# A change to a kernel

A Trainium2 kernel in raw Bass. Each change is traced through the code before it is run; then its result is given, and at the end why.

## The inputs

From the reference program:

~~~python
kernel_name = 'mk_macaron_d2_jaxref_r8_7416b0'
~~~

The reference program's inputs, by name, type and shape:

~~~text
L0_attn_x: float32 [4, 1024, 128]
L0_attn_Wq: float32 [128, 128]
L0_attn_bq: float32 [128]
L0_attn_Wk: float32 [128, 128]
L0_attn_bk: float32 [128]
L0_attn_Wv: float32 [128, 128]
L0_attn_bv: float32 [128]
L0_attn_Wo: float32 [128, 128]
L0_attn_bo: float32 [128]
L0_attn_projection: float32 [16, 32, 8]
L0_ffn_expert_sel: float32 [32, 128]
L0_ffn_keys: float32 [32, 128, 64]
L0_ffn_values: float32 [32, 64, 128]
L1_attn_P_q: float32 [16, 128, 64]
L1_attn_P_k: float32 [16, 128, 64]
L1_attn_P_v: float32 [16, 128, 64]
L1_attn_P_o: float32 [16, 128, 64]
L1_ffn_Wg: float32 [128, 8]
L1_ffn_W1: float32 [8, 128, 512]
L1_ffn_b1: float32 [8, 512]
L1_ffn_W2: float32 [8, 512, 128]
L1_ffn_b2: float32 [8, 128]
~~~

## The kernel

This version passes the check below. Parts that the changes do not touch are left out, as marked.

~~~python
from contextlib import ExitStack
from dataclasses import dataclass
from typing import Callable
import concourse.bass as bass
from concourse import mybir
F32 = mybir.dt.float32
F32R = mybir.dt.float32r
BF16 = mybir.dt.bfloat16
I32 = mybir.dt.int32
U32 = mybir.dt.uint32
ALU = mybir.AluOpType
ACT = mybir.ActivationFunctionType
AX = mybir.AxisListType
P = 128
BATCH, SEQ = 4, 1024
T = BATCH * SEQ
NT = T // P
BT = 4
BLK = BT * P
NB = T // BLK
LN_EPS = 1e-5
E0, F0, TOP0 = 32, 64, 4
NF0 = E0 * F0 // P
H0, HD0, FEAT0 = 16, 8, 32
NCH = H0 * FEAT0 // P
HPC = P // FEAT0
KVW = HPC * HD0
YAT_EPS, NORM_EPS, DEN_MIN = 0.1, 1e-8, 1e-6
E1, F1 = 8, 512
NF1 = E1 * F1 // P
# ... lines 31 to 43 left out
REGION = T + BLK
ROWS = E1 * REGION + BLK
# ... lines 46 to 76 left out
def build(nc, I, out):
    top = ExitStack()
    def sb(name, shape, dt, stack=top):
        return stack.enter_context(nc.sbuf_tensor(name, shape, dt))
    held = []
    free = []
    def sem(name):
        if free:
            return free.pop()
        held.append(nc.alloc_semaphore(name))
        return held[-1]
# ... lines 88 to 90 left out
    w32_mem = ExitStack()
    w32 = sb("w32", [P, 4, 2048], F32, w32_mem)
    w32_mem.close()
    wreg = sb("wreg", [P, 4, 2048], F32R)
    r = sb("r", [P, 2, BLK], F32)
    hg = sb("hg", [P, 2, BLK], F32)
    raw_mem = ExitStack()
    raw_all = sb("raw_all", [P, 4, H1 * DK], F32, raw_mem)
    raw_q, raw_k, raw_v, raw_o = (raw_all[:, k, :] for k in range(4))
    raw_mem.close()
    raw_flat = raw_all[:].rearrange("p a n -> p (a n)")
    HID = 5
    hidden = raw_flat[:, 0:HID * BLK].rearrange("p (s n) -> p s n", n=BLK)
    row_even = raw_flat[:, 4 * H1 * DK - 2 * BT * ROW:].rearrange("p (t c w) -> p t c w", t=BT, c=2)
    hh = sb("hh", [P, SLOTS, BLK], F32R)
    hl = sb("hl", [P, SLOTS, BLK], F32R)
    later_mem = ExitStack()
    later = sb("later", [P, T], F32, later_mem)
    later_mem.close()
    spare_sets_room = sb("spare_sets_room", [P, T], F32R)
    gate = sb("gate", [P, NT, 32], F32)
    ident = sb("ident", [P, P], F32)
    before = sb("before", [P, P], BF16)
# ... lines 114 to 117 left out
    sel32 = sb("sel32", [P, E0], F32)
    wg_centred = sb("wg_centred", [P, E1], F32)
    ln_eps = sb("ln_eps", [P, 1], F32)
    bias_of = sb("bias_of", [P, E1, F1 // P + 1], F32)
# ... lines 122 to 127 left out
    bias_now = sb("bias_now", [P, YSLOTS, F1 // P + 1], F32)
# ... lines 129 to 136 left out
    psum = top.enter_context(nc.psum_tensor("psum", [P, 8, BLK], F32))
    def bank(k):
        return psum[:, k, :]
    def tiles(k):
        return psum[:, k, :].rearrange("p (t d) -> p t d", t=BT)
    def blk(i, n=BLK):
        return bass.ds(i * n, n)
# ... lines 144 to 154 left out
    def ln_step(e, i, k, step, xn_ready, nt=BT):
# ... lines 156 to 173 left out
        elif k == LN_STEPS - 1:
            for t in range(nt):
                last = e.tensor_scalar(xn[:, t, :], x[:, bass.ds(i * nt + t, 1), :].rearrange("p a d -> p (a d)"),
                                       mv[:, t, 0:1], rs[:, t:t + 1], ALU.subtract, ALU.mult)
# ... lines 178 to 206 left out
    def split_dve(dve, S):
        def low(i):
            dve.wait_ge(S["xh_done"], i + 1)
            dve.tensor_tensor(xl[:, blk(i)], bank(i % 2), xh[:, blk(i)].bitcast(F32), ALU.subtract
                              ).then_inc(S["xl_done"], 1)
        for i in range(NB):
            if i >= 2:
                dve.wait_ge(S["xT_done"], i - 1)
            for t in range(BT):
                at = i * BT + t
                last = dve.tensor_scalar(ed[:, i % 2, t, :], x[:, at, :], aggr[:, at, 0:1], y_all[:, at:at + 1],
                                         ALU.subtract, ALU.mult)
            last.then_inc(S["xn_ready"], 1)
            if i >= 1:
                low(i - 1)
        low(NB - 1)
    def split_pe(pe, S, beside=None):
# ... lines 224 to 235 left out
    scope = ExitStack()
    w0 = sb("w0", [P, 2, 3, P], F32R, scope)
    wo0 = sb("wo0", [P, P], F32, scope)
    bcol = sb("bcol", [P, 3], F32, scope)
    bo_all = sb("bo_all", [P, P], F32, scope)
    headones = sb("headones", [P, P], F32, scope)
    m32 = sb("m32", [P, KVW], F32, scope)
    mask4 = sb("mask4", [P, HPC], F32, scope)
    ones32 = sb("ones32", [P, P], F32, scope)
    wkp, wqp = (sb(n, [P, 2, NCH * P], F32R, scope) for n in ("wkp", "wqp"))
    kv_bias = sb("kv_bias", [P, 2 * P], F32, scope)
    neg_bp = sb("neg_bp", [P, NCH * P], F32, scope)
    bp_rows, bp_cols = sb("bp_rows", [P, P], F32, scope), sb("bp_cols", [P, NCH], F32, scope)
    setup_mem = ExitStack()
    rawU = sb("rawU", [P, E0, F0], F32, setup_mem)
    rawD = sb("rawD", [P, NF0, P], F32, setup_mem)
    rawS = sb("rawS", [E0, P], F32, setup_mem)
    rawG = sb("rawG", [P, E1], F32, setup_mem)
    rawB1 = sb("rawB1", [NF1, P], F32, setup_mem)
    rawB2 = sb("rawB2", [E1, P], F32, setup_mem)
    rawA = sb("rawA", [P, 3, P], F32, setup_mem)
    rawP = sb("rawP", [P, NCH, HD0], F32, setup_mem)
# ... lines 258 to 264 stand in the diff
    flat_sums = sb("flat_sums", [P, 2], F32, scope)
    k_sum, k_root, rn = (sb(n, [P, BT * H0], F32, scope) for n in ("k_sum", "k_root", "rn"))
    q_norm, q_den, q_num = sb("q_norm", [P, 2, BLK], F32, scope), sb("q_den", [P, BLK], F32, scope), sb("q_num", [P, BLK], F32, scope)
    scope.close()
    turned_w, b_cols, pbd = raw_flat[:, 0:2 * P], raw_flat[:, 2 * P:3 * P], raw_flat[:, BLK:2 * BLK]
    raw_fold = raw_flat[:, 2 * BLK:4 * BLK].rearrange("p (k n) -> p k n", k=2)
    m_up = sb("m_up", [P, 2, NF1 * P], F32R)
# ... lines 272 to 277 stand in the diff
    o_dn = w32[:, 1, 0:NV]
    def dealt(w):
        return w.rearrange("p (j k e) -> p j k e", j=NF0, e=E0)
    def setup():
        XL = 4
        x_load, w_load, p_load = [sem(f"x_load{k}") for k in range(XL)], sem("w_load"), sem("p_load")
        s_load, u_load, d_load = sem("s_load"), sem("u_load"), sem("d_load")
        consts, fixed, cast = sem("consts"), sem("fixed"), sem("cast")
        s_turned, s_set, tr_done, a_hi = sem("s_turned"), sem("s_set"), sem("tr_done"), sem("a_hi")
        wp_done, wp_out, folded, fold_out, fold_raw = (sem(n) for n in ("wp_done", "wp_out", "folded", "fold_out", "fold_raw"))
        names = ("measured", "step", "set", "xn_ready", "xT_done", "xT_out", "xh_done", "filled", "logit_done", "gate_in", "max_done",
                 "top_set", "rest_set", "gate_set", "rest_done", "folds_out", "raw_read", "xT_read")
        S = {n: sem("op_" + n) for n in names}
        zeroed = sem("zeroed")
# ... lines 292 to 297 left out
        weights = ((dealt(f_uph), dealt(f_upl), rawU[:].rearrange("p e (j k) -> p j k e", j=NF0)),
                   (f_dnh.rearrange("p (j d) -> p j d", j=NF0), f_dnl.rearrange("p (j d) -> p j d", j=NF0), rawD[:]),
                   (w0[:, 0], w0[:, 1], rawA[:]))
        def sync(sp):
            for k in range(XL):
                some = blk(k, NT // XL)
                sp.dma_start(x[:, some, :], x_in[:, some, :]).then_inc(x_load[k], 16)
                if k == 0:
                    sp.dma_start(rawP[:], I["L0_attn_projection"].rearrange("(c h) f d -> (h f) c d", c=NCH)
# ... lines 307 to 309 left out
            values = I["L0_ffn_values"].rearrange("e (j k) d -> k e j d", j=NF0)
            for k in range(P // E0):
                sp.dma_start(rawD[k * E0:(k + 1) * E0], values[k]).then_inc(d_load, 16)
            sp.dma_start(rawG[:], I["L1_ffn_Wg"]).then_inc(w_load, 16)
            sp.dma_start(rawB1[:], I["L1_ffn_b1"].rearrange("e (q p) -> (e q) p", p=P)).then_inc(w_load, 16)
            sp.dma_start(rawB2[:], I["L1_ffn_b2"]).then_inc(w_load, 16)
            for k, n in enumerate("qkv"):
                sp.dma_start(rawA[:, k, :], I["L0_attn_W" + n]).then_inc(w_load, 16)
                sp.dma_start(bcol[:, k:k + 1], I["L0_attn_b" + n].rearrange("(p a) -> p a", a=1)).then_inc(w_load, 16)
            for k, n in enumerate("kv"):
                sp.dma_start(kv_bias[:, k * P:(k + 1) * P], I["L0_attn_b" + n].rearrange("(a p) -> a p", a=1).to_broadcast([P, P])
                             ).then_inc(w_load, 16)
            sp.dma_start(wo0[:], I["L0_attn_Wo"]).then_inc(w_load, 16)
            sp.dma_start(bo_all[:], I["L0_attn_bo"].rearrange("(a p) -> a p", a=1).to_broadcast([P, P])).then_inc(w_load, 16)
        def gpsimd(pool):
# ... lines 325 to 360 left out
            select(v, [[-FEAT0, HPC], [0, HD0]], 0, 1, ALU.is_ge, 0.0)
            select(v, [[FEAT0, HPC], [0, HD0]], FEAT0 - 1, -1, ALU.is_ge, 0.0)
            then(pool.memset(ones32[:], 1.0))
            pool.wait_ge(p_load, 16)
            for c in range(NCH):
                then(pool.tensor_copy(bigP[:, c], rawP[:, c:c + 1, :].to_broadcast([P, H0, HD0])))
                select(bigP[:, c], [[-FEAT0, H0], [0, HD0]], FEAT0 * HPC * c, 1, ALU.is_ge, 0.0)
                select(bigP[:, c], [[FEAT0, H0], [0, HD0]], FEAT0 - 1 - FEAT0 * HPC * c, -1, ALU.is_ge, 0.0)
            pool.tensor_copy(iota[0:1, 0:1], iota[0:1, 0:1]).then_inc(consts, 1)
            def low(i):
                pool.wait_ge(S["xT_out"], i + 1)
                pool.wait_ge(S["xh_done"], i + 1)
                pool.tensor_tensor(xl[:, blk(i)], xT[:, blk(i)], xh[:, blk(i)].bitcast(F32), ALU.subtract).then_inc(S["xT_read"], 1)
            def rest_of(k, part, parts):
                hi, lo, w = weights[k]
                pool.wait_ge(cast, k + 1)
                step = w.shape[1] // parts
                some = slice(part * step, (part + 1) * step)
                return pool.tensor_tensor(lo[:, some], w[:, some], hi[:, some].bitcast(F32), ALU.subtract)
            for i in range(NB):
                low(i)
# ... lines 382 to 386 left out
            for k, w in enumerate((wkp, wqp)):
                pool.wait_ge(fold_raw, k + 1)
                pool.wait_ge(fold_out, k + 1)
                pool.tensor_tensor(w[:, 1], raw_fold[:, k, :], w[:, 0].bitcast(F32), ALU.subtract).then_inc(S["raw_read"], 1)
        def tensor(pe):
# ... lines 392 to 397 left out
            def logits_of(i):
                pe.wait_ge(S["xT_out"], i + 1)
                wait_past(pe, S["gate_in"], i - 1)
                for t in range(BT):
                    last = pe.matmul(bank(B_L[i % 2])[:, t * E0:(t + 1) * E0], xT[:, blk(i * BT + t, P)], sel32[:],
                                     start=True, stop=True)
                last.then_inc(S["logit_done"], 1)
            def small_ones():
                pe.wait_ge(w_load, 16 * NLOAD)
                pe.wait_ge(consts, 2)
                pe.wait_ge(s_set, 1)
                for c in range(NCH):
# ... lines 410 to 416 left out
                pe.matmul(bank(B_M)[:, BLK // 2:BLK // 2 + E1], mean_of[:], rawG[:], start=True, stop=True).then_inc(tr_done, 1)
            def fold(k):
# ... lines 419 to 423 left out
                else:
                    pe.wait_ge(fold_out, 1)
                    for c in range(NCH):
# ... lines 427 to 430 left out
            pe.transpose(bank(B_P)[:, 0:E0], rawS[:], ident[0:E0, 0:E0]).then_inc(s_turned, 1)
# ... lines 432 to 442 left out
        def scalar(act):
# ... lines 444 to 455 left out
            def squash(i):
                act.wait_ge(S["logit_done"], i + 1)
                wait_past(act, S["gate_set"], i - ROOMS + 1)
                act.activation(gtok[i % ROOMS][:, :, 0:E0], bank(B_L[i % 2])[:, 0:P].rearrange("p (t e) -> p t e", t=BT), ACT.Sigmoid
                               ).then_inc(S["gate_in"], 1)
            def round_weights(k, load, count):
                hi, lo, w = weights[k]
                act.wait_ge(load, 16 * count)
                act.activation(hi, w, ACT.Copy).then_inc(cast, 1)
            def little_ones():
# ... lines 466 to 470 left out
                act.activation(bias_of[:, :, 0:F1 // P], bank(B_M)[:, 0:NF1].rearrange("p (e q) -> p e q", e=E1), ACT.Copy)
                act.activation(bias_of[:, :, F1 // P], bank(B_M)[:, NF1:NF1 + E1], ACT.Copy).then_inc(a_hi, 1)
            def fold(k):
# ... lines 474 to 478 left out
                elif k == 2:
                    act.activation(neg_bp[:], bank(B_P), ACT.Copy, scale=-1.0)
                    for c in range(NCH):
                        mine = slice(c * KVW, (c + 1) * KVW)
                        act.activation(bp_rows[mine, :], bank(B_P)[mine, c * P:(c + 1) * P], ACT.Copy)
                        act.activation(mask4[mine, :], headones[mine, :].rearrange("p (h d) -> p h d", d=HD0)
                                       [:, c * HPC:(c + 1) * HPC, 0], ACT.Copy)
                else:
                    act.activation(bp_cols[:], bank(B_V)[:, 0:NCH], ACT.Copy).then_inc(S["folds_out"], 1)
            act.wait_ge(s_turned, 1)
            act.activation(sel32[:], bank(B_P)[:, 0:E0], ACT.Copy).then_inc(s_set, 1)
            for i in range(NB + 2):
# ... lines 491 to 498 left out
                if i == 5:
                    round_weights(1, d_load, P // E0)
                if i == 6:
                    round_weights(2, w_load, NLOAD)
# ... lines 503 to 506 left out
        def choose(dve, k, parts=(0, 1, 2)):
            if 0 in parts:
                dve.wait_ge(S["gate_in"], k + 1)
# ... lines 510 to 515 left out
        def vector(dve):
# ... lines 517 to 530 left out
            for a in range(ROOMS):
                last = dve.memset(gtok[a][:, :, E0:], FILL)
# ... lines 533 to 546 left out
            dve.tensor_tensor(wg_centred[:], rawG[:], bank(B_M)[:, BLK // 2:BLK // 2 + E1], ALU.subtract)
        return Stage(S, tensor, scalar, vector, gpsimd, sync), late_dve
    top8 = sb("top8", [P, BT, 8], F32)
    GW = E0 + 8 - TOP0
# ... lines 551 to 556 left out
    def wait_past(e, semaphore, count):
        if not isinstance(count, int) or count > 0:
            e.wait_ge(semaphore, count)
# ... lines 560 to 563 left out
    def choose_gates(dve, k, S, gtok, left, wide, parts=(0, 1, 2)):
        if 0 in parts:
            apart(dve, spare_v)
            for t in range(BT):
                last = dve.max(top8[:, t, :], gtok[:, t, 0:E0])
            last.then_inc(S["max_done"], 1)
        if 1 in parts:
            dve.wait_ge(S["max_done"], k + 1)
            dve.memset(top8[:, :, TOP0:], FILL).then_inc(S["top_set"], 1)
            dve.wait_ge(S["top_set"], k + 1)
# ... lines 574 to 576 left out
            last.then_inc(S["rest_set"], 1)
        if 2 in parts:
            dve.wait_ge(S["rest_set"], k + 1)
            four = [BT, P // E0, E0]
            dve.tensor_tensor(wide.rearrange("p (t c e) -> p t c e", t=BT, c=P // E0),
                              gtok[:, :, 0:E0].unsqueeze(2).to_broadcast([P] + four),
                              left[:, :, 0:E0].unsqueeze(2).to_broadcast([P] + four), ALU.subtract).then_inc(S["gate_set"], 1)
    m16 = sb("m16", [P, 2 * E1, NT], BF16)
    eq, rest = (sb(n, [P, BT, E1], F32) for n in ("eq", "rest"))
# ... lines 586 to 608 left out
    def choose_step(dve, i, k, S, found):
# ... lines 610 to 631 left out
        elif k == 1:
            last = dve.tensor_tensor(below, raw, wide(most), ALU.subtract)
# ... lines 634 to 639 left out
        elif k == 5:
            last = dve.scalar_tensor_tensor(rest[:], m1, -3e38, below, ALU.mult, ALU.add)
        elif k == 6:
            last = dve.tensor_reduce(most[:], rest[:], AX.X, ALU.max)
        elif k == 7:
            last = dve.tensor_tensor(eq[:], rest[:], wide(most), ALU.is_equal)
# ... lines 646 to 650 left out
        elif k == 12:
            last = dve.tensor_tensor(shift[:], taken[:], before_e, ALU.subtract)
# ... lines 653 to 704 left out
    def experts(dve, S):
# ... lines 706 to 725 left out
        then(dve.tensor_tensor(first_of, shifted, first_of, ALU.subtract))
# ... lines 727 to 732 left out
    def positions(dve, S):
# ... lines 734 to 743 left out
        then(dve.tensor_tensor(both, ends[:, 1:], ends[:, 0:2 * E1], ALU.subtract))
        then(dve.tensor_scalar(adj[:, 0:E1], base[:, 0:E1], -1.0, None, ALU.mult))
        then(dve.tensor_tensor(adj[:, E1:], both[:, 0:E1], base[:, E1:], ALU.subtract))
# ... lines 747 to 772 left out
    def blank_rows(sp, blanked):
        with sp.Fori(0, ROWS // BLK) as k:
            sp.dma_start(rows[blk(k), :].rearrange("(t p) w -> p t w", p=P),
                         blank[:].unsqueeze(1).to_broadcast([P, BT, ROW])).then_inc(blanked, 16)
        sp.wait_ge(blanked, 16 * (ROWS // BLK))
    PAIRS = H1 // 2
    B_O = (4, 7)
    def heads_sems():
        return {n: sem("heads_" + n) for n in ("q_load", "k_load", "v_load", "o_load", "q_scaled", "q_hi", "k_hi", "v_hi",
# ... lines 782 to 801 left out
        act.activation(raw_q, raw_q, ACT.Copy, scale=-LOGIT_SCALE).then_inc(H["q_scaled"], 1)
# ... lines 803 to 806 left out
    def heads_low(dve, H):
        dve.wait_ge(H["k_hi"], 1)
        dve.tensor_tensor(k_l, raw_k, k_h.bitcast(F32), ALU.subtract)
        dve.wait_ge(H["q_hi"], 1)
        dve.tensor_tensor(q_l, raw_q, q_h.bitcast(F32), ALU.subtract)
        dve.wait_ge(H["v_hi"], 1)
        dve.tensor_tensor(v_lo, v_in, v_hi.bitcast(F32), ALU.subtract)
    def heads_deal(act, H):
        act.wait_ge(H["o_load"], 16)
        act.activation(dealt_o.rearrange("p (j k h) -> p j k h", j=NF2, h=H1),
                       raw_o.rearrange("p (h j k) -> p j k h", h=H1, j=NF2), ACT.Copy).then_inc(H["o_dealt"], 1)
    def heads_turned(act, H):
        for k in range(2):
# ... lines 820 to 843 stand in the diff
                 "back_done", "added", "xn_ready", "xT_done", "xh_done", "xl_done", "step", "blanked"]
        S = {n: sem(f"{ph}_{n}") for n in names}
        B_UP, B_G, B_OUT, B_BACK, B_XT = (0, 1, 3), 2, (4, 7), 5, 6
        GATES_AT = nf - 3
        kept = [hg[:, 0, :], hg[:, 1, :], m_dn[:, 1, 0:BLK].bitcast(F32)]
        RATE = 2
        AT_EVAC, AT_BACK, AT_ADD = nf + LAG, nf + LAG + 3, nf + LAG + 4
        AT_LN = AT_ADD + 1
        AT_XT = AT_LN + (LN_STEPS + RATE - 1) // RATE + 2 * (nf == NF0)
# ... lines 853 to 861 left out
        def col(w, j):
            return w[:, j * P:(j + 1) * P]
# ... lines 864 to 893 left out
        def next_low(dve, i):
            dve.wait_ge(S["xh_done"], i + 1)
            dve.tensor_tensor(xl[:, blk(i)], bank(B_XT), xh[:, blk(i)].bitcast(F32),
                              ALU.subtract).then_inc(S["xl_done"], 1)
# ... lines 898 to 908 left out
        def tensor(pe):
            def up_product(i, j, at, odd):
# ... lines 911 to 915 left out
                product3(pe, bank(B_UP[n % len(B_UP)]), col(up[0], j), col(up[1], j), i).then_inc(S["up_done"], 1)
            def gates_of(i):
                if i == 0:
                    pe.wait_ge(ahead["gate_in"], NB)
                wait_past(pe, S["g_copied"], i)
                pe.wait_ge(ahead["gate_set"], i + 1)
                spread_gates(pe, bank(B_G), later[:, blk(i)]).then_inc(S["g_done"], 1)
            def down_product(i, j, at, odd):
                n = i * nf + j
                s = j % SLOTS
                dst = bank(B_OUT[odd])
# ... lines 927 to 932 left out
                pe.matmul(dst, col(dn[1], j), hh[:, s, :], start=(j == 0), stop=False)
                pe.matmul(dst, col(dn[0], j), hl[:, s, :], start=False, stop=False)
                last = pe.matmul(dst, col(dn[0], j), hh[:, s, :], start=False,
                                 stop=(j == nf - 1))
                last.then_inc(S["dn_done"], 1)
# ... lines 938 to 961 left out
        def scalar(act):
# ... lines 963 to 966 left out
            def high(i, j, first):
                n = i * nf + j
                act.wait_ge(S["hg_done"], n + 1)
                if not first or j >= SLOTS:
                    act.wait_ge(S["dn_done"], n - SLOTS + 1)
                if n == 2:
                    act.wait_ge(ahead["raw_read"], 2)
                act.activation(hh[:, j % SLOTS, :], kept[n % len(kept)], ACT.Copy).then_inc(S["hi_done"], 1)
            def evacuate(i, odd, first):
                act.wait_ge(S["dn_done"], nf * i + nf)
                if not first:
                    act.wait_ge(S["back_done"], i)
                act.activation(oT, bank(B_OUT[odd]), ACT.Copy, scale=scale).then_inc(S["oT_ready"], 1)
            copy_gates(0)
            def one_block(i, at, odd, live=True):
                for j in range(nf):
                    if live:
                        high(i, j, at == 0)
# ... lines 985 to 991 left out
        def vector(dve):
            def apply_gate(i, j, at, odd):
# ... lines 994 to 997 left out
                if n >= len(kept):
                    wait_low(dve, *divmod(n - len(kept), nf))
                dve.scalar_tensor_tensor(kept[n % len(kept)], bank(B_UP[n % len(B_UP)]), 0.0, r[:, i % 2, :], ALU.max, ALU.mult
                                         ).then_inc(S["hg_done"], 1)
            def low(i, j, at):
                n = i * nf + j
                dve.wait_ge(S["hi_done"], n + 1)
                if at >= 1 or j >= SLOTS:
                    dve.wait_ge(S["dn_done"], n - SLOTS + 1)
                dve.tensor_tensor(hl[:, j % SLOTS, :], kept[n % len(kept)], hh[:, j % SLOTS, :].bitcast(F32),
                                  ALU.subtract).then_inc(S["lo_dve"], 1)
            def one_block(i, at, odd, live=True):
                for j in range(nf):
                    if live:
                        apply_gate(i, j, at, odd)
                        if j >= 1 and by_dve(j - 1):
                            low(i, j - 1, at)
# ... lines 1015 to 1026 left out
        def gpsimd(pool):
            def low(i, j, first):
                n = i * nf + j
                pool.wait_ge(S["hi_done"], n + 1)
                if not first or j >= SLOTS:
                    pool.wait_ge(S["dn_done"], n - SLOTS + 1)
                pool.tensor_tensor(hl[:, j % SLOTS, :], kept[n % len(kept)], hh[:, j % SLOTS, :].bitcast(F32),
                                   ALU.subtract).then_inc(S["lo_pool"], 1)
            def one_block(i, at, odd, live=True):
                for j in range(nf):
                    if live and not by_dve(j):
                        low(i, j, at == 0)
# ... lines 1039 to 1041 left out
            blank_rows(sp, S["blanked"])
        return Stage(S, tensor, scalar, vector, gpsimd, sync), Beside(late_pe, late_act, late_dve)
    def sort_sems(ph, first):
        names = ("up_done", "g_done", "g_copied", "hid_done", "dn_done", "oT_ready", "back_done", "added", "step", "root", "scaled",
                 "xT_done", "xT_copied", "logit_done", "r_init", "pick_step", "place_step", "counted", "filled", "tagged", "spaced", "all_counted",
                 "end_step", "logits_scaled", "pos_step", "listed", "sorted", "exp_done")
# ... lines 1048 to 1054 stand in the diff
    def first_gates(S):
        rooms, left = choice_rooms()
        gtok = rooms[0]
        def route(pe, dst):
            for t in range(BT):
                last = pe.matmul(dst[:, t * E0:(t + 1) * E0], later[:, blk(t, P)], sel32[:], start=True, stop=True)
            last.then_inc(S["routed"], 1)
        def squash(act, src):
            act.wait_ge(S["routed"], 1)
            act.activation(gtok[:, :, 0:E0], src[:, 0:P].rearrange("p (t e) -> p t e", t=BT), ACT.Sigmoid).then_inc(S["gate_in"], 1)
        def choose(dve, parts):
            if 0 in parts:
                dve.wait_ge(S["gate_in"], 1)
            choose_gates(dve, 0, S, gtok, left, gate_sets[:, 0], parts)
        def spread(pe, dst):
            pe.wait_ge(S["gate_set"], 1)
# ... lines 1071 to 1075 left out
    def sorted_ffn(S, nf, up, dn, relu, scale, first=False, ahead=None, closing=None, weights=None, used=()):
        H, M = (heads_sems(), moe_sems()) if first else (None, None)
# ... lines 1078 to 1080 left out
        B_UP, B_G, B_OUT, B_TURN, B_R = (0, 1, 2), 3, (4, 7), 5, 6
# ... lines 1082 to 1085 left out
        LATE = nf < NF0
# ... lines 1087 to 1095 left out
            return [k] if j == place % nf and 0 <= k < NB else []
        def last_apart(i, j, place, last):
            return ([k for k in blocks_at(i, j, place) if k < NB - 1] +
                    [k for k in blocks_at(i, j, last) if k == NB - 1])
        def behind(i, j):
            n = i * nf + j - BEHIND
# ... lines 1102 to 1107 stand in the diff
                    pe.wait_ge(ahead["xl_done"], i + 1)
                wait_past(pe, S["xT_copied"], i - 1)
                for t in range(BT):
                    last = pe.matmul(bank(B_TURN)[:, t * E0:(t + 1) * E0], later[:, blk(i * BT + t, P)], sel32[:], start=True, stop=True)
                last.then_inc(S["routed"], 1)
            def gates_of(i):
                wait_past(pe, S["g_copied"], i)
                if first:
                    pe.wait_ge(S["gate_set"], i + 1)
# ... lines 1117 to 1121 left out
            def up_product(i, j):
                n = i * nf + j
                wait_past(pe, S["hid_done"], n - len(B_UP) + 1)
                if first and j == 0 and i < 2:
                    pe.wait_ge(ahead["xl_done"], 1 if i == 0 else NB)
                product3(pe, bank(B_UP[n % len(B_UP)]), col(up[0], j), col(up[1], j), i).then_inc(S["up_done"], 1)
            def down_product(i, j):
                n = i * nf + j
                if j == 0:
# ... lines 1131 to 1137 stand in the diff
                pe.wait_ge(S["oT_ready"], k + 1)
                wait_past(pe, S["xT_copied"], k)
                if first:
                    pe.wait_ge(S["gate_in"], min(k + 2, NB))
                for t in range(BT):
                    last = pe.transpose(tiles(B_TURN)[:, t, :], oT[:, t * P:(t + 1) * P], ident[:])
# ... lines 1144 to 1188 left out
            pe.wait_ge(S["hid_done"], NB * nf)
            pe.wait_ge(S["g_copied"], NB)
            count_all(pe, S)
        def scalar(act):
            def copy_gates(i):
                act.wait_ge(S["g_done"], i + 1)
                wait_past(act, S["hid_done"], (i - 1) * nf)
                act.activation(hg[:, 1 - i % 2, :], bank(B_G), ACT.Copy).then_inc(S["g_copied"], 1)
            def evacuate(k):
                act.wait_ge(S["dn_done"], nf * (k + 1))
                wait_past(act, S["back_done"], k)
                act.activation(oT, bank(B_OUT[k % 2]), ACT.Copy, scale=scale).then_inc(S["oT_ready"], 1)
# ... lines 1201 to 1204 left out
            def squash(i):
                act.wait_ge(S["routed"], i + 1)
                wait_past(act, S["gate_set"], i)
                act.activation(gtok[:, :, 0:E0], bank(B_TURN)[:, 0:P].rearrange("p (t e) -> p t e", t=BT), ACT.Sigmoid
                               ).then_inc(S["gate_in"], 1)
            def widen_gates(i):
                act.wait_ge(ahead["p_set"], i // (NB // BATCH) + 1)
                if i == 0:
                    act.wait_ge(ahead["multiplied"], PAIRS * BATCH)
                wait_past(act, S["g_done"], i - 1)
# ... lines 1215 to 1226 stand in the diff
                        widen_gates(i + 1)
                    if first and j == MOE_AT and i == 0:
                        act.wait_ge(ahead["added"], NB)
                    if first and j == MOE_AT and i < E1:
                        moe_high(act, M, i)
# ... lines 1232 to 1244 left out
            if first:
                act.wait_ge(M["split"], E1)
                act.wait_ge(S["gate_set"], NB)
# ... lines 1248 to 1254 left out
        def vector(dve):
            def apply_gates(i, j):
# ... lines 1257 to 1259 left out
                    dve.wait_ge(S["g_copied"], i + 1)
                wait_past(dve, S["dn_done"], n - HID + 1)
                raw, gates_now, out = bank(B_UP[n % len(B_UP)]), hg[:, 1 - i % 2, :], hidden[:, n % HID, :]
                if relu:
                    last = dve.scalar_tensor_tensor(out, raw, 0.0, gates_now, ALU.max, ALU.mult)
# ... lines 1265 to 1270 stand in the diff
                dve.tensor_tensor(xb, xb, tiles(B_TURN), ALU.add).then_inc(S["added"], 1)
            dve.tensor_scalar(taken[:], iota[:, 0:E1], float(REGION), None, ALU.mult).then_inc(S["r_init"], 1)
            dve.memset(run[:, 0:1], 0.0).then_inc(S["r_init"], 1)
            dve.wait_ge(S["r_init"], 2)
            def choose(i, parts=(0, 1, 2)):
                if 0 in parts:
                    dve.wait_ge(S["gate_in"], i + 1)
                    wait_past(dve, S["step"], NORMS * (i - 1))
                    if i == 1:
                        dve.wait_ge(ahead["step"], NORMS * NB)
                choose_gates(dve, i, S, gtok, left, gate_sets[:, i % 2], parts)
            if first:
                dve.memset(gtok[:, :, E0:], FILL).then_inc(S["cleared"], 1)
                dve.wait_ge(S["cleared"], 1)
            for i in range(PERIODS):
# ... lines 1286 to 1291 stand in the diff
                        for n in range(COUNT_AT, CHOOSE):
                            choose_step(dve, k, n, S, bank(B_R))
                    for part, at in enumerate(CHOICE):
                        if first and j == at and i < NB - 1:
                            choose(i + 1, (part,))
                    for n in range(COUNT_AT):
# ... lines 1298 to 1310 left out
        def gpsimd(pool):
            def paced(k, m):
                return min(nf * (k + 1) + PLACE + 2 + m * nf // 8, NB * nf)
            if first:
                moe_low(pool, M, 0)
            else:
                pool.wait_ge(ahead["blanked"], 16 * (ROWS // BLK))
            for k in range(NB):
                if first and k + 1 < E1:
                    moe_low(pool, M, k + 1)
# ... lines 1321 to 1327 left out
        def sync(sp):
            if first:
                moe_load(sp, M)
                sp.wait_ge(S["dn_done"], NB * nf)
# ... lines 1332 to 1334 left out
    UNROLL = SEQ // BLK
    KVN = P + 1 + HPC
# ... lines 1337 to 1373 left out
    feat_k = [raw_flat[:, 0:BT * NCH * KVN].rearrange("p (t c w) -> p t c w", t=BT, c=NCH), feat_odd[:]]
    inv_at = BT * NCH * KVN
    k_inv = [raw_flat[:, inv_at + a * BLK:inv_at + (a + 1) * BLK].rearrange("p (t c w) -> p t c w", t=BT, c=NCH) for a in range(2)]
    k_sq = raw_flat[:, inv_at + 2 * BLK:inv_at + 3 * BLK]
    def linear_kv(ahead, late):
        names = ("kv_done", "f_done", "biased", "squared", "reduced", "rooted", "n_set", "inv", "spread", "scaled", "f_ready", "cleared",
                 "sums_done", "fin_step", "y_ready", "turned", "kept", "summed", "ks_read", "w_load")
        S = {n: sem(f"a0_{n}") for n in names}
# ... lines 1382 to 1390 left out
        def heads_of(i, lo, hi):
            return feat_k[i % 2][:, :, :, lo:hi].rearrange("p t c w -> p (t c) w")
# ... lines 1393 to 1405 left out
        def tensor(pe):
# ... lines 1407 to 1421 left out
            def sums(i):
                b, u = divmod(i, UNROLL)
# ... lines 1424 to 1431 left out
                for t in range(BT):
                    for k in range(2):
                        for c in range(NCH):
# ... lines 1435 to 1442 left out
            pe.wait_ge(ahead["hg_done"], NB * NF0)
# ... lines 1444 to 1455 left out
                if i == 1:
                    late.tensor(pe)
                if there(i - 1):
                    sums(i - 1)
        def sync(sp):
# ... lines 1461 to 1469 stand in the diff
                last = pool.memset(feat_k[a][:, :, :, P:P + 1], 1.0)
            last.then_inc(S["cleared"], 1)
            for i in range(NB):
                pool.wait_ge(S["spread"], i + 1)
                wait_past(pool, S["sums_done"], i - 1)
# ... lines 1475 to 1492 left out
        def keep(dve, b):
            dve.wait_ge(S["turned"], b + 1)
            dve.tensor_tensor(kvbd[:, b].rearrange("p k (c w) -> p (k c) w", c=NCH),
                              bank(B_T)[:, 0:2 * P].rearrange("p (g w) -> p g w", w=KVW),
                              m32[:].unsqueeze(1).to_broadcast([P, 2 * NCH, KVW]), ALU.mult).then_inc(S["kept"], 1)
# ... lines 1498 to 1512 left out
        def vector(dve):
# ... lines 1514 to 1520 left out
            def features(i, t):
# ... lines 1522 to 1524 left out
                dve.tensor_tensor(feat_k[i % 2][:, t, :, 0:P], bank(B_F[n % len(B_F)]).rearrange("p (c f) -> p c f", c=NCH),
                                  neg_bp[:].rearrange("p (c f) -> p c f", c=NCH), ALU.max).then_inc(S["f_ready"], 1)
            def norms(i, n):
# ... lines 1528 to 1532 left out
                elif n == 1:
                    dve.wait_ge(S["rooted"], i + 1)
                    dve.tensor_scalar(heads_of(i, P + 1, KVN), k_root[:].rearrange("p (g h) -> p g h", h=HPC), NORM_EPS, None, ALU.add
                                      ).then_inc(S["n_set"], 1)
                else:
                    dve.wait_ge(S["n_set"], i + 1)
                    wait_past(dve, S["spread"], i)
                    dve.reciprocal(rn[:].rearrange("p (g h) -> p g h", h=HPC), heads_of(i, P + 1, KVN)).then_inc(S["inv"], 1)
# ... lines 1541 to 1559 left out
            dve.wait_ge(S["cleared"], 1)
# ... lines 1561 to 1601 left out
    feat_q = [raw_flat[:, a * NCH * BLK:(a + 1) * NCH * BLK].rearrange("p (c n) -> p c n", c=NCH) for a in range(2)]
    q_sq, r_wide, o_cols, q_raw = r[:, 0, :], r[:, 1, :], hg[:, 0, :], hg[:, 1, :]
    def linear_q(ahead, end_pe, end_dve, gates):
# ... lines 1605 to 1607 left out
        S = {n: sem(f"a0q_{n}") for n in names}
        B_Q, B_S, B_NUM, B_DEN, B_T, B_XT, B_Y = 0, (1, 2), 3, 4, 5, 6, 7
# ... lines 1610 to 1631 left out
        def tensor(pe):
# ... lines 1633 to 1635 left out
            def features(i, c):
                n = i * NCH + c
# ... lines 1638 to 1643 left out
            def attend(i, k):
                if k == 0:
                    pe.wait_ge(S["relu_done"], NCH * (i + 1))
# ... lines 1647 to 1649 left out
                for c in range(NCH):
# ... lines 1651 to 1654 left out
            def turn_den(i):
                pe.wait_ge(S["den_set"], i + 1)
                wait_past(pe, S["o_ready"], i)
                if i + 1 == ROUTE_AT:
                    pe.wait_ge(gates.S["gate_in"], 1)
# ... lines 1660 to 1716 left out
        def scalar(act):
# ... lines 1718 to 1725 left out
            def features(i, c):
                n = i * NCH + c
# ... lines 1728 to 1787 left out
        def next_low(dve, i):
            dve.wait_ge(S["xT_out"], i + 1)
            dve.tensor_tensor(xl[:, blk(i)], later[:, blk(i)], xh[:, blk(i)].bitcast(F32), ALU.subtract).then_inc(S["xl_done"], 1)
# ... lines 1791 to 1866 left out
    def experts_sems(ph):
        names = ("up_done", "act_done", "hi_done", "lo_done", "dn_done", "xt_done", "xh_done", "xl_done", "w_up", "w_dn",
                 "oT_ready", "back_done", "y_out", "spaced", "weight_step", "weighted")
        S = {n: sem(f"{ph}_{n}") for n in names}
        S["x_load"] = [sem(f"{ph}_x_load{a}") for a in range(2)]
        S["y_sent"] = answers_sems(ph)
        return S
    def answers_sems(ph):
        return [sem(f"{ph}_y_sent{a}") for a in range(YSLOTS)]
    def sent_through(b):
        return 16 * XT * (b // YSLOTS + 1)
    def moe_experts(S, before):
        Q = F1 // P
# ... lines 1880 to 1886 left out
        hid = [r[:, 0, 0:XB], r[:, 1, 0:XB], gates[:, 0:XB], gates[:, BLK:BLK + XB]]
        yT = hg[:, 0, 0:XB]
        B_UP, B_OUT, B_BACK, B_XT = (0, 1, 2, 3), (4, 7), 5, 6
# ... lines 1890 to 1910 left out
        def tensor(pe):
# ... lines 1912 to 1918 left out
            def up(b, j):
# ... lines 1920 to 1925 left out
                high, low = (w_now[:, b % 2, k, cols] for k in (0, 1))
                pe.matmul(dst, high, xb[:, b % 2, 1], start=True, stop=False)
                pe.matmul(dst, low, xb[:, b % 2, 0], start=False, stop=False)
                pe.matmul(dst, high, xb[:, b % 2, 0], start=False, stop=True).then_inc(S["up_done"], 1)
            def down(b, j):
# ... lines 1931 to 1935 left out
                dst, cols = cut(B_OUT[b % 2]), slice(j * P, (j + 1) * P)
                high, low = (w_now[:, b % 2, k, cols] for k in (2, 3))
                pe.matmul(dst, low, hh[:, j, 0:XB], start=(j == 0), stop=False)
                pe.matmul(dst, high, hl[:, j, 0:XB], start=False, stop=False)
                pe.matmul(dst, high, hh[:, j, 0:XB], start=False, stop=(j == Q - 1)).then_inc(S["dn_done"], 1)
# ... lines 1941 to 1964 left out
        def scalar(act):
# ... lines 1966 to 1972 left out
            def high(b, j):
                n = b * Q + j
                act.wait_ge(S["act_done"], n + 1)
                if b >= 1:
                    act.wait_ge(S["dn_done"], n - Q + 1)
                act.activation(hh[:, j, 0:XB], hid[j], ACT.Copy).then_inc(S["hi_done"], 1)
            def evacuate(b):
                act.wait_ge(S["dn_done"], (b + 1) * Q)
                if b >= 1:
                    act.wait_ge(S["back_done"], b)
                act.activation(yT, cut(B_OUT[b % 2]), ACT.Identity, bias=bias_now[:, b % YSLOTS, Q:Q + 1]
# ... lines 1984 to 1989 left out
            def one(b):
                for j in range(Q):
# ... lines 1992 to 1995 left out
                    if j == 0 and there(b - 1):
                        high(b - 1, Q - 1)
                    if j >= 1 and there(b):
                        high(b, j - 1)
# ... lines 2000 to 2004 left out
        def vector(dve):
            def low(b, j):
                n = b * Q + j
                dve.wait_ge(S["hi_done"], n + 1)
                if b >= 1:
                    dve.wait_ge(S["dn_done"], n - Q + 1)
                dve.tensor_tensor(hl[:, j, 0:XB], hid[j], hh[:, j, 0:XB].bitcast(F32), ALU.subtract
                                  ).then_inc(S["lo_done"], 1)
            def up_weights(b, e):
# ... lines 2014 to 2018 left out
                for k in range(2):
                    last = dve.tensor_copy(w_now[:, b % 2, k], m_up[:, k, bass.ds(e * F1, F1)])
                last.then_inc(S["w_up"], 1)
            def down_weights(b, e):
                if b >= 2:
                    dve.wait_ge(S["dn_done"], (b - 1) * Q)
                for k in range(2):
                    last = dve.tensor_copy(w_now[:, b % 2, 2 + k], m_dn[:, k, bass.ds(e * F1, F1)])
                last.then_inc(S["w_dn"], 1)
            def next_low(b):
                dve.wait_ge(S["xh_done"], b + 1)
                dve.tensor_tensor(xb[:, b % 2, 1], cut(B_XT), xb[:, b % 2, 0].bitcast(F32), ALU.subtract
# ... lines 2031 to 2046 left out
            for b in range(SPARSE + 2):
                nxt = expert(b + 1) if there(b + 1) else None
                for j in range(Q):
                    if j == 0 and there(b - 1):
                        low(b - 1, Q - 1)
# ... lines 2052 to 2076 left out
    def moe_combine(before, S, beside=None):
        final = beside is None
        B_XT = (4, 5, 6, 7, 0, 1, 2, 3)
# ... lines 2080 to 2097 left out
        def scalar(act):
# ... lines 2099 to 2121 left out
            def high(i):
                act.wait_ge(S["xT_done"], i + 1)
                act.activation(xh[:, blk(i)], bank(B_XT[i]), ACT.Copy).then_inc(S["xh_done"], 1)
# ... lines 2125 to 2149 left out
        def vector(dve):
# ... lines 2151 to 2188 left out
            def low(i):
                dve.wait_ge(S["xh_done"], i + 1)
                dve.tensor_tensor(xl[:, blk(i)], bank(B_XT[i]), xh[:, blk(i)].bitcast(F32), ALU.subtract
                                  ).then_inc(S["xl_done"], 1)
# ... lines 2193 to 2239 left out
        def tensor(pe):
            if final:
                return
            for i in range(NB):
                if i == 2 * PAIR + 1:
                    beside.next(pe)
                if i in by_act:
                    pe.wait_ge(S["xn_act"], by_act.index(i) + 1)
                else:
                    pe.wait_ge(S["xn_dve"], by_dve.index(i) + 1)
# ... lines 2250 to 2257 left out
    def softmax_diagonal(split, used):
        names = ("projected", "out_act", "out_dve", "k_hi", "k_lo", "q_hi", "q_lo", "multiplied", "scored", "mx_done", "diag_in",
                 "exp_done", "own_turned", "arg_set", "all_exp", "inverted", "p_set", "blanked")
        S = {n: sem(f"a1_{n}") for n in names}
# ... lines 2262 to 2323 left out
        def gpsimd(pool):
            def split(v):
# ... lines 2326 to 2331 left out
                pool.tensor_tensor(KL[s], KF[s], KH[s].bitcast(F32), ALU.subtract).then_inc(S["k_lo"], 1)
# ... lines 2333 to 2335 left out
                pool.tensor_tensor(QL[s], QF, QH[s].bitcast(F32), ALU.subtract).then_inc(S["q_lo"], 1)
                wait_past(pool, S["scored"], v and scored_before(v - 1, ORDER.index(DIAG), 1) + 1)
                pool.tensor_tensor(prod, QF, KF[s], ALU.mult).then_inc(S["multiplied"], 1)
            split(0)
            for u in range(1, UNITS):
                split(u)
                if u == UNITS // 2:
                    pool.wait_ge(S["blanked"], 16 * (ROWS // BLK))
# ... lines 2344 to 2365 left out
        def project(pe, v, k):
# ... lines 2367 to 2371 left out
            if k == 0 and v < 2:
                pe.wait_ge(split["xl_done"], 2 if v == 0 else 4)
# ... lines 2374 to 2377 left out
        def tensor(pe):
# ... lines 2379 to 2424 left out
            for u in range(UNITS):
# ... lines 2426 to 2428 left out
                if u == 0:
                    pe.wait_ge(split["xl_done"], NB)
# ... lines 2431 to 2460 left out
        def arguments(dve, b, src):
            all_t = batch_of(arg, b).rearrange("p (c k) e -> p c k e", k=2)
            dve.wait_ge(S["exp_done"], (b + 1) * PAIRS * NS)
            dve.tensor_tensor(all_t, all_t, turned_own(src), ALU.subtract).then_inc(S["arg_set"], 1)
# ... lines 2465 to 2540 left out
    def program():
# ... lines 2542 to 2553 left out
        split = {n: sem("m0c_" + n) for n in names}
        split["y_in"] = [sem(f"m0c_y_in{a}") for a in range(4)]
# ... lines 2556 to 2563 left out
        last = {n: sem("m1c_" + n) for n in ("summed", "added", "stored")}
# ... lines 2565 to 2654 left out
~~~

## The check

Each version is built for the chip and then run in the instruction-level simulator with its race detector on. The run must end, and the outputs must be finite and agree with the reference within bounds. A version can fail by a data race, a semaphore race, a deadlock, NaN or inf, wrong values, a read of memory that it has not written, or a refusal by the build. The simulator fills memory that was never written with NaN and refuses most reads of bytes that still belong to an earlier tile.

## Change 1, to the kernel above

~~~diff
--- before.py
+++ after.py
@@ -258,7 +258,10 @@
     bigP = sb("bigP", [P, NCH, H0, HD0], F32, setup_mem)
     mean_of = sb("mean_of", [P, P], F32, setup_mem)
     setup_mem.close()
-    feat_odd = sb("feat_odd", [P, BT, NCH, P + 1 + HPC], F32, scope)
+    feat_mem = ExitStack()
+    feat_odd = sb("feat_odd", [P, BT, NCH, P + 1 + HPC], F32, feat_mem)
+    feat_mem.close()
+    parts_room = sb("parts_room", [P, BT * NCH * (P + 1 + HPC)], F32R, scope)
     kvbd = sb("kvbd", [P, BATCH, 2, P], F32, scope)
     kv_flat = sb("kv_flat", [P, BATCH, 2], F32, scope)
     y_sums, own_four, v_sum = sb("y_sums", [P, 2 * P], F32, scope), sb("own_four", [P, HPC], F32, scope), sb("v_sum", [P, 1], F32, scope)
@@ -272,6 +275,8 @@
     m_dn = sb("m_dn", [P, 2, NF1 * P], F32R)
     f_uph, f_upl = wreg[:, 0, :], wreg[:, 1, :]
     f_dnh, f_dnl, f_dn = wreg[:, 2, :], wreg[:, 3, :], w32[:, 2, :]
+    THRICE = (0, 1, 11, 13, 14, 15)
+    ONCE = [(2, 11), (12, 13)]
     NV = H1 * DK
     q_h, q_l, k_h, k_l = (wreg[:, 2 + k // 2, (k % 2) * NV:(k % 2 + 1) * NV] for k in range(4))
     v_h, v_l = (wreg[:, 0, k * NV:(k + 1) * NV] for k in range(2))
@@ -820,24 +825,28 @@
             act.wait_ge(H["o_turned"], k + 1)
             act.activation(o_dn[:, k * BLK:(k + 1) * BLK], bank(B_O[k]), ACT.Copy)
     MOE_AT = 7
-    staged = w32[:, 3, :].rearrange("p (a w n) -> p a w n", a=2, w=2)
+    MOE_ORDER = (5, 0, 1, 2, 3, 4, 6, 7)
+    staged = w32[:, 3, 2 * P:2 * P + 2 * F1].rearrange("p (w n) -> p w n", w=2)
     def moe_sems():
-        return {"load": [sem(f"moe_load{a}") for a in range(2)], "cast": sem("moe_cast"), "split": sem("moe_split")}
+        return {"load": sem("moe_load"), "cast": sem("moe_cast"), "split": sem("moe_split")}
     def moe_load(sp, M):
         W1 = I["L1_ffn_W1"].rearrange("e d f -> d e f")
         W2 = I["L1_ffn_W2"].rearrange("e (q p) d -> p (e q) d", p=P)
         for e in range(E1):
-            wait_past(sp, M["split"], e - 1)
-            sp.dma_start(staged[:, e % 2, 0], W1[:, e, :]).then_inc(M["load"][e % 2], 16)
-            sp.dma_start(staged[:, e % 2, 1].rearrange("p (q d) -> p q d", q=BT), W2[:, blk(e, BT), :]).then_inc(M["load"][e % 2], 16)
+            wait_past(sp, M["split"], e)
+            k = MOE_ORDER[e]
+            sp.dma_start(staged[:, 0], W1[:, k, :]).then_inc(M["load"], 16)
+            sp.dma_start(staged[:, 1].rearrange("p (q d) -> p q d", q=BT), W2[:, blk(k, BT), :]).then_inc(M["load"], 16)
     def moe_high(act, M, e):
-        act.wait_ge(M["load"][e % 2], 32 * (e // 2 + 1))
-        act.activation(m_up[:, 0, blk(e)], staged[:, e % 2, 0], ACT.Copy)
-        act.activation(m_dn[:, 0, blk(e)], staged[:, e % 2, 1], ACT.Copy).then_inc(M["cast"], 1)
+        act.wait_ge(M["load"], 32 * (e + 1))
+        k = MOE_ORDER[e]
+        act.activation(m_up[:, 0, blk(k)], staged[:, 0], ACT.Copy)
+        act.activation(m_dn[:, 0, blk(k)], staged[:, 1], ACT.Copy).then_inc(M["cast"], 1)
     def moe_low(pool, M, e):
         pool.wait_ge(M["cast"], e + 1)
-        pool.tensor_tensor(m_up[:, 1, blk(e)], staged[:, e % 2, 0], m_up[:, 0, blk(e)].bitcast(F32), ALU.subtract)
-        pool.tensor_tensor(m_dn[:, 1, blk(e)], staged[:, e % 2, 1], m_dn[:, 0, blk(e)].bitcast(F32), ALU.subtract
+        k = MOE_ORDER[e]
+        pool.tensor_tensor(m_up[:, 1, blk(k)], staged[:, 0], m_up[:, 0, blk(k)].bitcast(F32), ALU.subtract)
+        pool.tensor_tensor(m_dn[:, 1, blk(k)], staged[:, 1], m_dn[:, 0, blk(k)].bitcast(F32), ALU.subtract
                            ).then_inc(M["split"], 1)
     def gated(ph, ahead, choose_late, nf, up, dn, scale):
         names = ["up_done", "g_done", "g_copied", "hg_done", "hi_done", "lo_dve", "lo_pool", "dn_done", "oT_ready",
@@ -1048,7 +1057,7 @@
         if not first:
             names += ("g_wide",)
         if first:
-            names += ("routed", "gate_in", "cleared", "max_done", "top_set", "rest_set", "gate_set")
+            names += ("routed", "gate_in", "cleared", "max_done", "top_set", "rest_set", "gate_set", "hid_hi", "hid_lo")
         S = {n: sem(f"{ph}_{n}") for n in names}
         S["sent"] = [sem(f"{ph}_sent{a}") for a in range(2)]
         return S
@@ -1102,6 +1111,21 @@
             return [divmod(n, nf)] if 0 <= n < NB * nf else []
         def col(w, j):
             return w[:, j * P:(j + 1) * P]
+        def thrice(j):
+            return first and j in THRICE
+        def nth(i, j):
+            return i * len(THRICE) + THRICE.index(j)
+        def parted(i, j):
+            a = nth(i, j) % 2
+            if i >= NB // 2 - 1:
+                return [spare_sets_room[:, (2 * a + k) * BLK:(2 * a + k + 1) * BLK] for k in range(2)]
+            if i == 0:
+                return [parts_room[:, (2 * a + k) * BLK:(2 * a + k + 1) * BLK] for k in range(2)]
+            return [m_up[:, k, blk(E1 - 1 - a)] for k in range(2)]
+        def wait_parted(e, i, j):
+            if nth(i, j) >= 2:
+                k, m = divmod(nth(i, j) - 2, len(THRICE))
+                e.wait_ge(S["dn_done"], k * nf + THRICE[m] + 1)
         def tensor(pe):
             def route(i):
                 if i == 1:
@@ -1131,7 +1155,15 @@
                     wait_past(pe, S["oT_ready"], i - 1)
                 pe.wait_ge(S["hid_done"], n + 1)
                 if first and n == 0:
-                    pe.wait_ge(weights, 16 * (P // E0))
+                    pe.wait_ge(weights, 16 * len(ONCE) * (P // E0))
+                if thrice(j):
+                    high, low = parted(i, j)
+                    pe.wait_ge(S["hid_lo"], nth(i, j) + 1)
+                    pe.matmul(bank(B_OUT[i % 2]), col(f_dnl, j), high, start=(j == 0), stop=False)
+                    pe.matmul(bank(B_OUT[i % 2]), col(f_dnh, j), low, start=False, stop=False)
+                    pe.matmul(bank(B_OUT[i % 2]), col(f_dnh, j), high, start=False, stop=(j == nf - 1)
+                              ).then_inc(S["dn_done"], 1)
+                    return
                 pe.matmul(bank(B_OUT[i % 2]), col(dn, j), hidden[:, n % HID, :], start=(j == 0), stop=(j == nf - 1)
                           ).then_inc(S["dn_done"], 1)
             def back(k):
@@ -1215,12 +1247,18 @@
                 act.activation(r[:, i % 2, :].rearrange("p (t c h) -> p t c h", t=BT, h=H1),
                                gate[:, blk(i, BT), 0:H1].unsqueeze(2).to_broadcast([P, BT, P // H1, H1]), ACT.Copy
                                ).then_inc(S["g_wide"], 1)
+            def high(i, j):
+                act.wait_ge(S["hid_done"], i * nf + j + 1)
+                wait_parted(act, i, j)
+                act.activation(parted(i, j)[0], hidden[:, (i * nf + j) % HID, :], ACT.Copy).then_inc(S["hid_hi"], 1)
             if not first:
                 widen_gates(0)
                 copy_gates(0)
                 widen_gates(1)
             for i in range(PERIODS):
                 for j in range(nf):
+                    if i < NB and thrice(j):
+                        high(i, j)
                     if i == 0 and closing:
                         closing.scalar(act, j)
                     if not first and j == 1 and 1 <= i < NB - 1:
@@ -1265,6 +1303,12 @@
                 else:
                     last = dve.tensor_tensor(out, raw, gates_now, ALU.mult)
                 last.then_inc(S["hid_done"], 1)
+            def low(i, j):
+                dve.wait_ge(S["hid_hi"], nth(i, j) + 1)
+                wait_parted(dve, i, j)
+                high, rest = parted(i, j)
+                dve.tensor_tensor(rest, hidden[:, (i * nf + j) % HID, :], high.bitcast(F32), ALU.subtract
+                                  ).then_inc(S["hid_lo"], 1)
             def add_residual(k):
                 dve.wait_ge(S["back_done"], k + 1)
                 xb = x[:, blk(k, BT), :]
@@ -1286,6 +1330,9 @@
                 for j in range(nf):
                     if i < NB:
                         apply_gates(i, j)
+                    n = i * nf + j - 1
+                    if 0 <= n < NB * nf and thrice(n % nf):
+                        low(*divmod(n, nf))
                     if i == 0 and closing:
                         closing.vector(dve, j)
                     for k in last_apart(i, j, PLACE, LAST_PLACE):
@@ -1461,9 +1508,10 @@
             sp.wait_ge(ahead["dn_done"], NB * NF0)
             values = I["L0_ffn_values"].rearrange("e (j k) d -> k e j d", j=NF0)
             for k in range(P // E0):
-                sp.dma_start(f_dn.rearrange("p (j d) -> p j d", j=NF0)[k * E0:(k + 1) * E0], values[k]
-                             ).then_inc(S["w_load"], 16)
-            sp.wait_ge(S["w_load"], 16 * (P // E0))
+                for lo, hi in ONCE:
+                    sp.dma_start(f_dn.rearrange("p (j d) -> p j d", j=NF0)[k * E0:(k + 1) * E0, lo:hi], values[k][:, lo:hi]
+                                 ).then_inc(S["w_load"], 16)
+            sp.wait_ge(S["w_load"], 16 * len(ONCE) * (P // E0))
         def gpsimd(pool):
             pool.wait_ge(ahead["dn_done"], NB * NF0)
             for a in range(2):
~~~

### Trace

1. Hunks in order.
 - `feat_odd` moves to a stack that is closed at once, and `parts_room` (F32R, 4·4·133 = 2128 words) takes the same bytes.
 - `THRICE` and `ONCE` are new.
 - `staged` shrinks to one buffer, `w32[:, 3, 256:1280]`, with one load semaphore. `MOE_ORDER` permutes the experts.
 - `hid_hi` and `hid_lo` are added.
 - The helpers `thrice`, `nth`, `parted`, `wait_parted` are added.
 - `down_product` gets a three-product path, with the weights wait at 128.
 - ScalarE gets `high`, and VectorE gets `low` one position later.
 - The `f_dn` reload covers only the `ONCE` columns.

2. Are all 16 down weights defined? `ONCE` covers j = 2..10 and 12. `THRICE` covers 0, 1, 11, 13, 14, 15. Together they give 0..15 with no overlap. `w32` and `wreg` share bytes, so `f_dn` is the row of `f_dnh`. The reload overwrites columns 2..10 and 12, and the six others keep the rounded high part that the setup cast wrote. `staged` covers words 256..1279 of row 3, which are columns 2..9 of `f_dnl`, and none of the six is there. Whether some unseen line of the linear stages writes row 2 or 3 is not printed.

3. Does the reload count match? There are four k times two ranges, 16 each, so 128. The sync wait and `16 * len(ONCE) * (P // E0)` on TensorE both say 128. The slices `[k*32:(k+1)*32, lo:hi]` and `values[k][:, lo:hi]` have equal shapes. The reload follows `ahead["dn_done"]` at NB·NF0, after the gated stage's last reads.

4. Is `parts_room` free in block 0? It aliases `feat_odd`, which `feat_k[1]` uses in `linear_kv`. The query stage uses `feat_q` in `raw_flat`. The four parts use 2048 of 2128 words. The first write comes after `hid_done` 1, and the up product behind that depends on attention output made from those sums.

5. `m_up` starts where `scope` started, so it overlaps `parts_room`. Bytes before it: w0 3072, wo0 512, bcol 12, bo_all 512, headones 512, m32 128, mask4 16, ones32 512, wkp and wqp 8192, kv_bias 1024, neg_bp 2048, bp_rows 512, bp_cols 16, about 17068 plus small padding. The used parts end near 25260. The low plane of `m_up` begins at 16384, with 2048 bytes per expert, so the parts lie on low blocks 0..4. Expert 5's low block is 26624..28671 and its high block 10240..12287, both clear. This is the expert cast in block 0.

6. Block 1 casts expert 0, whose low block lies under the parts. Are the block 0 products finished? ScalarE runs `high(1, 1)` before `moe_high` at j = 7. `nth(1,1)` = 7, and 7−2 = 5 gives k = 0, m = 5, hence `dn_done` ≥ 16. All block 0 reads are done, and GpSimd follows through `cast`. That closes the overlap.

7. Blocks 1 and 2 use `m_up` blocks 7 and 6. These overlay `kv_bias`, `neg_bp`, `y_sums` and part of `q_norm`. ScalarE passed `ahead["added"]` ≥ NB at block 0, j = 7. The experts written in blocks 1 and 2 are 0 and 1. Experts 6 and 7 arrive in blocks 6 and 7, long after `high(3, 1)` has waited for `dn_done` 48.

8. Blocks 3..7 use `spare_sets_room[:, 0:2048]`, the bytes of `later` blocks 0..3. The last printed reader there is `route(3)`. The first write, `high(3,0)`, waits for `hid_done` 49, which needs the gates of block 3, hence `gate_set` and `gate_in` of that routing. `route(4)` reads words 2048 onward. The closing `next_low` reads are covered by `xl_done` at NB before the up product of block 1. Where the transposed copies behind `xT_copied` go is left out.

9. Slot reuse: parts alternate on `nth % 2`. `high(0,11)` has nth 2 and waits for `dn_done` 1. `high(1,0)` has nth 6 and waits for 15. `high(7,15)` has nth 47 and waits for item 45, (7,13), value 126. `low` repeats the wait. A done product n implies `hid_lo` and `hid_hi` for n, so `apply_gates` rewriting `hidden` after `dn_done` n−4 is also safe for the two new readers.

10. Can the new waits form a cycle? VectorE does `apply_gates(n)` and then `low(n-1)`. For 13, 14, 15, `high(15)` needs product 13. That product needs `hid_lo` of 13, issued after `apply_gates(14)`, and an up product a few ahead whose wait is only `hid_done` n−2. With a lag of up to HID this advances. Across the boundary, `high(k+1,0)` needs product 14 and `high(k+1,1)` product 15, with the same shape. The last `low(7,15)` falls at block 8, j = 0, so it needs `PERIODS` above NB, which the trailing evacuation also requires.

11. ScalarE now waits for VectorE at position n. A cycle would need VectorE, earlier than n, to wait for ScalarE work placed at n or later, such as `choose` on `squash`, `add_residual` on `evacuate`, or the closing pair. The printed order puts `high` before `closing.scalar(j)`, and VectorE reaches `closing.vector(j)` only after `apply_gates(j)`, so `high(0,j)` can go. The offsets of the other pairs are left out, so this remains open but unsupported.

12. Single staging buffer: DMA e waits for `split` ≥ e, ScalarE waits for 32(e+1), and GpSimd reads before it raises `split`. Both transfers of a pair must fully land for the total, and the next pair starts only after `split`. No foreign increment can fill the count. For the cycle: ScalarE at (e,7) needs `moe_low(e-1)`, behind GpSimd's paced work of iteration e−3, bounded near `up_done` 16(e−2)+PLACE+16. With a PLACE inside a block this is at or below about 16e, which TensorE and VectorE reach without ScalarE passing (e,7).

13. Operand rules: the three products take F32R weights and F32R moving parts of 512 columns into one bank. `start` is set only at j = 0 on the first of three, and `stop` only at j = 15. The Trainium skill's PSUM page says that a matmul without the first flag adds where the written bit is set, so F32 and F32R products share the group. ScalarE and VectorE write F32R in SBUF in the same forms as `hh` and `hl`. Numerically, hi·hi + hi·lo + lo·hi drops only lo·lo. `rest` in `low` is a local name.

14. Weighing: no printed line gives a fault. The riskiest access is GpSimd writing expert 0's low block over `parts_room`, closed by `e.wait_ge(S["dn_done"], k * nf + THRICE[m] + 1)` at `high(1,1)`. The remaining risk is a cycle through hidden placement constants, or a hidden user of `later` or `f_dnl`. The forecast is a pass.

Verdict before the run: it passes the check (chance of passing: 77 in 100).

### Result

The version passed the check. It also gave the right result on a Trainium2 chip.

## Why change 1 passed

A near version failed with a data race:

~~~text
RaceCondition: Single-core race (core 0)
WRITE(m_up) without proper synchronization with prior op READ(rn) which is Activation instruction #354, but this WRITE is only synchronized with Activation instructions through #353.
Prior Instruction I-12504 : ACT Activation wait:S[a0q_w_turned]>=7 out=[dt.float32@r_set+512:[[1024, 128], [1, 512]]] in=[dt.float32@rn_set:[[64, 128], [1, 64], [0, 8]], 0, 1, 0] func=ActivationFunctionType.Copy  update:S[a0q_wide]++1
[cut]
~~~

From that version to this one:

~~~diff
--- before.py
+++ after.py
@@ -259,5 +259,8 @@
     mean_of = sb("mean_of", [P, P], F32, setup_mem)
     setup_mem.close()
-    feat_odd = sb("feat_odd", [P, BT, NCH, P + 1 + HPC], F32, scope)
+    feat_mem = ExitStack()
+    feat_odd = sb("feat_odd", [P, BT, NCH, P + 1 + HPC], F32, feat_mem)
+    feat_mem.close()
+    parts_room = sb("parts_room", [P, BT * NCH * (P + 1 + HPC)], F32R, scope)
     kvbd = sb("kvbd", [P, BATCH, 2, P], F32, scope)
     kv_flat = sb("kv_flat", [P, BATCH, 2], F32, scope)
@@ -823,4 +826,5 @@
             act.activation(o_dn[:, k * BLK:(k + 1) * BLK], bank(B_O[k]), ACT.Copy)
     MOE_AT = 7
+    MOE_ORDER = (5, 0, 1, 2, 3, 4, 6, 7)
     staged = w32[:, 3, 2 * P:2 * P + 2 * F1].rearrange("p (w n) -> p w n", w=2)
     def moe_sems():
@@ -831,14 +835,17 @@
         for e in range(E1):
             wait_past(sp, M["split"], e)
-            sp.dma_start(staged[:, 0], W1[:, e, :]).then_inc(M["load"], 16)
-            sp.dma_start(staged[:, 1].rearrange("p (q d) -> p q d", q=BT), W2[:, blk(e, BT), :]).then_inc(M["load"], 16)
+            k = MOE_ORDER[e]
+            sp.dma_start(staged[:, 0], W1[:, k, :]).then_inc(M["load"], 16)
+            sp.dma_start(staged[:, 1].rearrange("p (q d) -> p q d", q=BT), W2[:, blk(k, BT), :]).then_inc(M["load"], 16)
     def moe_high(act, M, e):
         act.wait_ge(M["load"], 32 * (e + 1))
-        act.activation(m_up[:, 0, blk(e)], staged[:, 0], ACT.Copy)
-        act.activation(m_dn[:, 0, blk(e)], staged[:, 1], ACT.Copy).then_inc(M["cast"], 1)
+        k = MOE_ORDER[e]
+        act.activation(m_up[:, 0, blk(k)], staged[:, 0], ACT.Copy)
+        act.activation(m_dn[:, 0, blk(k)], staged[:, 1], ACT.Copy).then_inc(M["cast"], 1)
     def moe_low(pool, M, e):
         pool.wait_ge(M["cast"], e + 1)
-        pool.tensor_tensor(m_up[:, 1, blk(e)], staged[:, 0], m_up[:, 0, blk(e)].bitcast(F32), ALU.subtract)
-        pool.tensor_tensor(m_dn[:, 1, blk(e)], staged[:, 1], m_dn[:, 0, blk(e)].bitcast(F32), ALU.subtract
+        k = MOE_ORDER[e]
+        pool.tensor_tensor(m_up[:, 1, blk(k)], staged[:, 0], m_up[:, 0, blk(k)].bitcast(F32), ALU.subtract)
+        pool.tensor_tensor(m_dn[:, 1, blk(k)], staged[:, 1], m_dn[:, 0, blk(k)].bitcast(F32), ALU.subtract
                            ).then_inc(M["split"], 1)
     def gated(ph, ahead, choose_late, nf, up, dn, scale):
@@ -1113,4 +1120,6 @@
             if i >= NB // 2 - 1:
                 return [spare_sets_room[:, (2 * a + k) * BLK:(2 * a + k + 1) * BLK] for k in range(2)]
+            if i == 0:
+                return [parts_room[:, (2 * a + k) * BLK:(2 * a + k + 1) * BLK] for k in range(2)]
             return [m_up[:, k, blk(E1 - 1 - a)] for k in range(2)]
         def wait_parted(e, i, j):
~~~

The easiest place to break is the first use of the high and low parts, in block 0 of the sorted stage. There `if i == 0 and closing:` still runs work of the attention stage behind `high(i, j)`.

The near version had no block 0 branch in `parted`. `low(0, 0)` therefore wrote `m_up[:, 1, blk(7)]`, bytes 30720 to 32767 of the region that `scope` and `m_up` share. By the printed shapes `rn` sits at about 31272, inside that block. The message shows ScalarE #354 reading `rn` for `a0q_wide`, with the write ordered only through #353. Likely #353 is `high(0, 0)`, whose `hid_hi` the writer waits for, and #354 is closing work behind it.

Now `if i == 0:` returns `parts_room`, about bytes 17068 to 25260, over `feat_odd`, which only the finished key and value stage used. `m_up` parts begin in block 1. There VectorE waits for `hid_hi` 7, which ScalarE raises after `act.wait_ge(ahead["added"], NB)` and after the closing reads.

The new room lies under low blocks 0 to 4, so `MOE_ORDER` casts expert 5 in block 0. Expert 0 follows after `high(1, 1)` has waited for `dn_done` 16. The deciding rule, that a write needs an order against every earlier read of its bytes, comes from the message.

The trace in hindsight. The forecast was right. Steps 4 to 6 carry it: the room in block 0, its byte overlap and `dn_done` 16 all recount correctly. 

Step 7 is incomplete. Its list "kv_bias, neg_bp, y_sums and part of q_norm" leaves out, among others, the tails of `wqp` and `kvbd`, and `rn`, the buffer of the near failure. Its `ahead["added"]` wait still covers them. Step 14 ranks the expert 0 write as riskiest and does not name the closing reads of block 0.

Steps 2, 8, 10, 11 and 12 leaned on left-out lines: users of rows 2 and 3, the `xT_copied` destination, `PERIODS`, the offsets of the pairs other than the closing one, and `PLACE`. The passing check found no fault in any of them, and the chip result was right.

To carry over. When scratch parts are placed on bytes shared with an earlier stage, map them in bytes against each old buffer. Check that the first write waits for that stage's trailing reads, including closing work interleaved into the new stage's first block.
